# A change to a kernel

A Trainium2 kernel in raw Bass. Each change is traced through the code before it is run; then its result is given, and at the end why.

## The inputs

From the reference program:

~~~python
kernel_name = 'mk_vit_tower_d2_tok_img256_r4_578780'
~~~

The reference program's inputs, by name, type and shape:

~~~text
x: float32 [4, 1, 1024, 64]
L0_tok_d_gamma_batched: float32 [1024, 1024]
L0_tok_Wq: float32 [64, 64]
L0_tok_bq: float32 [64]
L0_tok_Wk: float32 [64, 64]
L0_tok_bk: float32 [64]
L0_tok_Wv: float32 [64, 64]
L0_tok_bv: float32 [64]
L0_tok_Wo: float32 [64, 64]
L0_tok_bo: float32 [64]
L0_tok_prelu_a: float32 []
L0_attn_ln_gamma: float32 [64]
L0_attn_ln_beta: float32 [64]
L0_attn_Wq: float32 [64, 64]
L0_attn_bq: float32 [64]
L0_attn_Wk: float32 [64, 64]
L0_attn_bk: float32 [64]
L0_attn_Wv: float32 [64, 64]
L0_attn_bv: float32 [64]
L0_attn_Wpos: float32 [64, 64]
L0_attn_u_bias: float32 [4, 16]
L0_attn_v_bias: float32 [4, 16]
L0_attn_Wout: float32 [64, 64]
L0_attn_bout: float32 [64]
L0_ffn_ln1_w: float32 [64]
L0_ffn_ln2_w: float32 [64]
L0_ffn_wq: float32 [64, 64]
L0_ffn_wk: float32 [32, 64]
L0_ffn_wv: float32 [32, 64]
L0_ffn_wo: float32 [64, 64]
L0_ffn_router_w: float32 [8, 64]
L0_ffn_w1: float32 [8, 170, 64]
L0_ffn_w2: float32 [8, 64, 170]
L0_ffn_w3: float32 [8, 170, 64]
L1_attn_W: float32 [64, 64]
L1_attn_b: float32 [64]
L1_ffn_Wg: float32 [64, 8]
L1_ffn_bg: float32 [8]
L1_ffn_W1: float32 [8, 64, 256]
L1_ffn_b1: float32 [8, 256]
L1_ffn_W2: float32 [8, 256, 64]
L1_ffn_b2: float32 [8, 64]
~~~

## The kernel

This version passes the check below. Parts that the changes do not touch are left out, as marked.

~~~python
from contextlib import ExitStack
import numpy as np
import concourse.bass as bass
from concourse import mybir
from concourse.alu_op_type import AluOpType as ALU
F32 = mybir.dt.float32
F32R = mybir.dt.float32r
BF16 = mybir.dt.bfloat16
F16 = mybir.dt.float16
I32 = mybir.dt.int32
U32 = mybir.dt.uint32
ACT = mybir.ActivationFunctionType
X = mybir.AxisListType.X
P = 128
B, T, D = 4, 1024, 64
NC = T // P
HALF = 512
H, DH = 4, 16
E = 8
# ... lines 20 to 22 left out
GH = 256
NG = E * GH // P
TOPK = 64
DUP = D // DH
PREP = 3
# ... lines 28 to 36 left out
EXPONENTS = [-0.5, -0.5, 0.5]
POWERS = [(1, 0), (2, 0), (1, 0), (2, 1), (1, 2), (1, 0)]
# ... lines 39 to 47 stand in the diff
        views[name] = tensor[:, at:at + width]
        at += width
# ... lines 50 to 71 left out
def build(nc, t, out):
    with ExitStack() as ctx:
        def sb(name, shape, dt=F32):
            return ctx.enter_context(nc.sbuf_tensor(name, shape, dt))
        sems = {}
        def sem(name):
            if name not in sems:
                sems[name] = ctx.enter_context(nc.semaphore(name))
            return sems[name]
# ... lines 81 to 83 left out
        ident, parts, prelu, b1e = (view[n] for n in ("identity", "parts", "prelu", "b1"))
# ... lines 85 to 88 left out
        projections = sb("projections_sb", [D + 1, sum(w for _, w in PROJECTIONS)])
        view = parts_of(projections, PROJECTIONS)
# ... lines 91 to 99 stand in the diff
        m_lo = region[0:D, LO].rearrange("p (w q n) -> p w q n", w=2, q=NQ)
        m_hi = region[:, HI][:, 0:2 * NQ * P].rearrange("p (w q n) -> p w q n", w=2, q=NQ)
        m_down = region[:, HI][:, 2 * NQ * P:3 * NQ * P].rearrange("p (q n) -> p q n", q=NQ)
        e_lo = region[0:D, 0:NG * P].rearrange("p (q n) -> p q n", q=NG)
# ... lines 104 to 106 left out
        kept = {n: nc.dram_tensor(f"kept_{n}", shape, F32, kind="Internal").ap() for n, shape in
                (("m_lo", (D, 2 * NQ * P)), ("m_hi", (P, 3 * NQ * P)), ("e_lo", (D, NG * P)), ("e_hi", (P, 2 * NG * P)))}
        exponents = sb("exponents", [P, len(EXPONENTS), NC])
# ... lines 110 to 117 stand in the diff
        area = sb("area", [P, 6 * T + 8])
        assert nc.sbuf_base == base + 4 * (6 * T + 8)
        def at(name, offset, shape, dt=F32R):
            return nc.alloc_sbuf_tensor_at(name, shape, dt, offset=base + 4 * offset)
        q1 = at("q1", 0, [P, 2, T + 1])
        q2 = at("q2", 2 * T + 8, [P, 2, T])
        q2_late = at("q2_late", 4 * T + 8, [P, 2, T])
# ... lines 125 to 128 left out
        assert nc.sbuf_base == rounded_at + 8 * HALF
        probs = sb("probs", [P, 2, 4, T])
        probsT_at = -(-nc.sbuf_base // 32) * 32
        probsT = sb("probsT", [P, 2, SPLIT, HALF], F32R)
# ... lines 133 to 147 stand in the diff
        cosb = sb("cosb", [P, 2, T])
        work = sb("work", [P, T])
# ... lines 150 to 168 left out
        S = [ctx.enter_context(nc.psum_tensor(f"scores{i}", [P, T], F32)) for i in range(2)]
        R = [ctx.enter_context(nc.psum_tensor(f"ring{i}", [P, HALF], F32)) for i in range(2)]
        C = [ctx.enter_context(nc.psum_tensor(f"context{i}", [P, HALF], F32)) for i in range(2)]
        def f(ap):
            return ap.bitcast(F32)
# ... lines 174 to 176 left out
        def load_gate(load):
            by_tile = t["gateT"].rearrange("(c p) t -> p c t", p=P)
            load(gate_a[:], by_tile[:, 0:6, :])
            load(cosb[:], by_tile[:, 6:8, :])
        a_q_hi, a_q_lo, a_keys = (stack_a[:, k * T:(k + 1) * T] for k in range(3))
        rounded_wide = rounded[:].rearrange("p a t -> p (a t)")
# ... lines 183 to 189 stand in the diff
        raw_down = raw[:, 2 * NQ * P:2 * NQ * P + NQ * D]
        raw_e = raw[:, 2 * NQ * P + NQ * D:2 * NQ * P + NQ * D + NG * P]
        raw_e_down = work[:]
        e_hi_made = big[:, 6 * T:6 * T + NG * P].bitcast(F32R)
# ... lines 194 to 199 left out
        below = [work[:], nc.alloc_sbuf_tensor_at("below", [P, T], F32, offset=rounded_at)[:]]
        spare = nc.alloc_sbuf_tensor_at("spare", [P, T], F32, offset=xc_at)
        sums, squares, count, seen, low, high, above, missed, edge_low, edge_high, slope, most, least = (
            cut[:, k, :] for k in range(13))
# ... lines 204 to 206 left out
        def half(j):
            return slice(j * HALF, (j + 1) * HALF)
# ... lines 209 to 214 left out
        with nc.Block() as block:
            zeroed, loaded, made = sem("zeroed"), sem("loaded"), sem("made")
# ... lines 217 to 221 left out
            def _(pool):
                for n, (where, value) in enumerate(fills):
                    if n:
                        pool.wait_ge(zeroed, n)
                    nc.gpsimd.memset(where, value).then_inc(zeroed, 1)
# ... lines 227 to 232 left out
            def loader(engine, signal, count):
                def load(dst, src):
                    count[0] += 1
                    engine.dma_start(dst, src).then_inc(signal, 16)
                return load
            @block.sync
            def _(sp):
                load = loader(sp, sem("weights_loaded"), n_weights)
                load(raw[:, 0:2 * NQ * P + NQ * D + NG * P], t["experts_up"])
                load(raw_e_down, t["experts_down"])
                load = loader(sp, loaded, n_loads)
# ... lines 244 to 257 left out
                sp.dma_start(cosb[:], by_tile[:, 6:8, :]).then_inc(sem("first_gate"), 16)
                sp.wait_ge(sem("first_gate"), 32)
# ... lines 260 to 267 stand in the diff
                for dst, src, _ in up_parts:
                    nc.scalar.activation(dst, src, ACT.Copy).then_inc(sem("weights_hi"), 1)
# ... lines 270 to 275 left out
            def _(dve):
                for i, (hi, src, lo) in enumerate(up_parts):
                    dve.wait_ge(sem("weights_hi"), i + 1)
                    nc.vector.tensor_tensor(lo, src[0:D, :], f(hi[0:D, :]), ALU.subtract).then_inc(sem("weights_lo"), 1)
                for i, (dst, src) in enumerate(down_parts):
                    hi, lo = both_halves(dst)
# ... lines 282 to 285 left out
                n = [0]
                def step(ins):
# ... lines 288 to 304 stand in the diff
                    if k < 2:
                        src = wqk_raw[:, 0:D].rearrange("m (g t d) -> m t g d", g=2, t=2)[:, k]
                    else:
                        src = wqk_raw[:, D:D + 2 * DH].rearrange("m (g d) -> m g d", g=2)
                    src = src.rearrange("m g (o d) -> m g o d", o=1)
                    out_ = qk_c[:, k].rearrange("m x (g k d) -> m x g k d", g=2, k=DUP)
                    for x, d0, s0, w in ((0, 0, 0, DH), (1, 0, DH // 2, DH // 2), (1, DH // 2, 0, DH // 2)):
                        step(nc.vector.tensor_copy(out_[:, x, :, :, d0:d0 + w],
# ... lines 313 to 319 stand in the diff
                    step(nc.vector.tensor_copy(hi[:], pe_raw[:, i, :]))
                    for b in range(2):
# ... lines 322 to 335 stand in the diff
                self.name, self.groups, self.causal = name, groups, causal
                self.scores_read = "scores_used" if name == "D" else "probs"
# ... lines 338 to 349 left out
            def wait_slot(self, eng, k):
# ... lines 351 to 353 left out
                if kind == "T":
                    eng.wait_ge(self.s("lo"), self.t_at[(x, j)] + 1)
# ... lines 356 to 364 left out
            def bank(self, *step):
# ... lines 366 to 368 left out
            def tensor(self, pe, scores, values, fix=None, prepare=None, make_values=None, after_scores=None):
                for kind, x, j in self.steps:
                    if after_scores and (kind, x, j) == ("T", 0, 0):
                        after_scores()
                    if kind == "P":
                        self.wait_wide(pe, self.turn[(kind, x, j)])
                        prepare(x, j, self.bank(kind, x, j)).then_inc(self.s("prep"), 1)
                    elif kind == "S":
                        self.wait_wide(pe, self.turn[(kind, x, j)])
                        ins = scores(x)
                        if fix is None:
                            ins.then_inc(self.s("scores"), 1)
                    elif kind == "V":
                        make_values()
                    elif kind == "F":
                        self.wait_slot(pe, self.slot[(kind, x, j)])
                        fix(x, R[self.slot[(kind, x, j)] % 2]).then_inc(self.s("scores"), 1)
                    elif kind == "T":
# ... lines 387 to 390 left out
                        for a in range(w // P, 4):
                            ins = nc.tensor.transpose(R[k % 2][:, chunk(a)], probs[:, x % 2, a, chunk(j)], ident[:])
                        ins.then_inc(self.s("turned"), 1)
# ... lines 394 to 413 left out
            def take_lo(self, dve, x, j):
                m, k, w = self.t_at[(x, j)], self.slot[("T", x, j)], self.width(x, j)
                dve.wait_ge(self.s("hi"), m + 1)
                nc.vector.tensor_tensor(probsT[:, 1, m % SPLIT, w:HALF], R[k % 2][:, w:HALF],
                                        f(probsT[:, 0, m % SPLIT, w:HALF]), ALU.subtract).then_inc(self.s("lo"), 1)
            def n_products(self):
                return len(self.t_at)
        AB = Attend("B", 2 * H, prep=True)
        AC = Attend("C", 2 * H, causal=True)
        AD = Attend("D", 2)
        lasting = set(sems) | {"stored"}
        with nc.Fori(0, B) as seq:
            with nc.Block() as block:
                @block.sync
                def _(sp):
# ... lines 429 to 432 left out
                    for hh in range(H):
                        b = hh % 2
                        copy = lambda dst, src: sp.dma_start(f(dst), f(src)).then_inc(sem("B_copied"), 16)
# ... lines 436 to 463 left out
                def _(pool):
                    def hidden_lo(name, rounds):
                        for n in range(rounds):
# ... lines 467 to 471 left out
                            nc.gpsimd.tensor_tensor(probsT[:, 1, n % SPLIT, :], hidden[:, n % 3, :],
                                                    f(probsT[:, 0, n % SPLIT, :]), ALU.subtract)\
                                .then_inc(sem(f"{name}_lo"), 1)
                    for n, (k, p) in enumerate(POWERS):
                        pool.wait_ge(sem("power_base"), n + 1)
# ... lines 477 to 486 stand in the diff
                                pool.wait_ge(sem("B_prep_dve"), 4 * hh + 2)
                                if hh:
                                    pool.wait_ge(turned, 2 * hh)
                                    pool.wait_ge(sem("B_prep_act"), 3 * hh - 1)
                                nc.gpsimd.tensor_tensor(work[:], cosb[:, 0, :], cosb[:, 1, :], ALU.add).then_inc(turned, 1)
                                pool.wait_ge(turned, 2 * hh + 1)
# ... lines 493 to 498 stand in the diff
                                if m > BY_VECTOR:
                                    pool.wait_ge(sem("D_top"), TOP_ORDER.index(m - 1) + 1)
                                nc.gpsimd.tensor_tensor(spare[:], unread[:, 3 + m - BY_VECTOR, :], probs[:, m // 4, m % 4, :],
                                                        ALU.mult).then_inc(sem("D_below"), 1)
                        for name, power, rounds in (("M", SWIGLU_POWER, 2 * NQ), ("E", len(POWERS) - 1, 2 * NG)):
                            if n == power:
                                if name == "E":
                                    pool.wait_ge(sem("D_products"), AD.n_products())
                                pool.wait_ge(sem("powered"), n + 1)
# ... lines 508 to 511 left out
                def _(pe):
                    mm = nc.tensor.matmul
                    def project(dst, w, src, k, done):
                        for j in range(2):
                            ins = mm(dst(j), w, src[0:k, half(j)], start=True, stop=True)
                        ins.then_inc(done, 1)
                    def by_token(dst, src, w, k, n, done):
                        for c in range(NC):
                            ins = mm(dst[:, c * n:(c + 1) * n], src[0:k, chunk(c)], w, start=True, stop=True)
                        ins.then_inc(done, 1)
                    def up(bank, lo, hi, j):
                        mm(bank, hi, x_stack[:, half(j)], start=True, stop=False)
                        return mm(bank, lo, x_stack[0:D, half(j)], start=False, stop=True)
                    def turn(src, done):
                        for c in range(NC):
                            ins = nc.tensor.transpose(S[0][0:D, chunk(c)], src[:, c, :], ident[:])
                        ins.then_inc(done, 1)
                    def normalise(x):
                        pe.wait_ge(sem(f"{x}_recip"), 1)
                        for i in range(NC):
                            ins = nc.tensor.transpose(S[0][0:D, chunk(i)], work[:, i * D:(i + 1) * D], ident[:])
                        ins.then_inc(sem(f"{x}_spread"), 1)
                    project(lambda j: S[0][:, half(j)], tok_w["q"][:], fm, D + 1, sem("A_q"))
                    project(lambda j: S[1][:, half(j)], tok_w["k"][:], fm, D + 1, sem("A_k"))
                    by_token(R[0], fm, tok_w["v"][:], D + 1, D, sem("A_v"))
                    pe.wait_ge(sem("A_q_hi"), 1)
                    pe.wait_ge(sem("A_split"), 2)
                    for s in range(NC + 1):
                        if s < NC:
                            if s >= 2:
                                pe.wait_ge(sem("A_gated"), s - 1)
                            for j in range(2):
                                mm(S[s % 2][:, half(j)], a_keys[:, chunk(s)], a_q_hi[:, half(j)],
                                   start=True, stop=False)
                                ins = mm(S[s % 2][:, half(j)], a_keys[:, chunk(s)], a_q_lo[:, half(j)],
                                         start=False, stop=True)
                            ins.then_inc(sem("A_scores"), 1)
                        if s >= 1:
# ... lines 550 to 552 left out
                            for j in range(2):
                                ins = mm(C[j][0:D, :], v_tok[:, s - 1, :], probs[:, 0, (s - 1) % 2, half(j)],
                                         start=(s == 1), stop=(s == NC))
                            ins.then_inc(sem("A_products"), 1)
                    pe.wait_ge(sem("A_mix_copied"), 2)
# ... lines 558 to 568 stand in the diff
                           skip_group_check=True)
                        return mm(dst, q2_late[:, b, chunk(i)], k2_late[:, b, j0:j1], start=False, stop=True,
                                  skip_group_check=True)
                    def scores_b(n):
                        hh, i = n // NC, n % NC
                        b, bank = hh % 2, AB.bank("S", n, 0)
                        if i == 0:
                            pe.wait_ge(sem("B_prep_dve"), 4 * (hh + 1))
                            pe.wait_ge(sem("B_prep_act"), 3 * (hh + 1))
# ... lines 578 to 584 stand in the diff
                                mm(bank[:, j0:j1], q1[:, b, chunk(i)], k1[:, j0:j1], start=True, stop=False,
                                   skip_group_check=True)
                                mm(bank[:, j0:j1], q2[:, b, chunk(i)], k2[:, b, j0:j1], start=False, stop=True,
# ... lines 588 to 591 left out
                    def fix_b(n, bank):
                        hh, i = n // NC, n % NC
                        b, j1 = hh % 2, min((i + 1) * P + 2, T)
                        late_scores(bank[:, 0:j1 - i * P], b, i, i * P, j1)
                        return mm(bank[:, 256:256 + j1 - i * P], q2[D:P, b, chunk(i)], k2[D:P, b, i * P:j1],
                                  start=True, stop=True, skip_group_check=True)
                    AB.tensor(pe, scores_b, lambda x, j: v_pad[:, j, x // 2, :], fix_b, prepare_b,
# ... lines 599 to 615 stand in the diff
                    by_token(C[0], fm, wv_c[:], D, 2 * DH, sem("C_v"))
                    for x in range(2):
                        pe.wait_ge(sem("C_rope"), 7 + x)
                        project_c(2, x, [S[x][:, half(j)] for j in range(2)])
# ... lines 620 to 632 left out
                    by_token(R[0], fm2, wo_c[:], D, D, sem("C_out"))
# ... lines 634 to 636 left out
                    by_token(R[0], fm, router[:], D, E, sem("M_logits"))
                    def spread_gates(name):
                        pe.wait_ge(sem(f"{name}_gates"), 1)
                        for c in range(NC):
                            ins = nc.tensor.transpose(C[c // 4][0:E, chunk(c % 4)], gates[:, c, :], ident[:])
                        ins.then_inc(sem(f"{name}_gates_turned"), 1)
# ... lines 643 to 654 left out
                    def sum_by_token(name):
                        for j in range(2):
                            pe.wait_ge(sem(f"{name}_summed"), j + 1)
                            for c in range(4 * j, 4 * j + 4):
                                ins = nc.tensor.transpose(S[0][:, c * D:(c + 1) * D], context_sum[:, chunk(c)], ident[0:D, 0:D])
                        ins.then_inc(sem(f"{name}_by_token"), 1)
                    def gate_and_up(n):
                        if n >= 2:
                            pe.wait_ge(sem("M_hidden"), n - 1)
                        for w, done in enumerate((sem("M_gate"), sem("M_up"))):
                            up(S[n % 2][:, half(w)], m_lo[:, w, n % NQ, :], m_hi[:, w, n % NQ, :], n // NQ).then_inc(done, 1)
# ... lines 666 to 688 left out
                    for c in range(NC):
                        ins = nc.tensor.transpose(S[0][:, chunk(c)], work[:, chunk(c)], ident[:])
# ... lines 691 to 697 left out
                    def scores_d(n):
                        for j in range(2):
                            mm(S[n % 2][:, half(j)], d_stack[:, chunk(n)], d_hi[:, half(j)], start=True, stop=False)
                            ins = mm(S[n % 2][:, half(j)], d_stack[:, chunk(n)], d_lo[:, half(j)],
# ... lines 702 to 705 left out
                    for c in range(NC):
                        ins = nc.tensor.transpose(S[0][:, c * D:(c + 1) * D], context_sum[:, chunk(c)], ident[0:D, 0:D])
# ... lines 708 to 735 left out
                def _(act):
                    fn = nc.scalar.activation
                    def copy(dst, src):
                        return fn(dst, src, ACT.Copy)
                    def softmax_of(att, width):
                        scored = []
                        def exponential():
                            if scored:
                                x = scored.pop()
                                g, a = x // 4, x % 4
                                act.wait_ge(att.s("max"), x + 1)
                                if g >= 2:
                                    act.wait_ge(att.s("turned"), att.t_until(g - 2))
                                w = width(x)
                                fn(probs[:, g % 2, a, 0:w], att.bank("S", x, 0)[:, 0:w], ACT.Exp, bias=nmax[:, x:x + 1],
                                   accum_out=rsum[:, x:x + 1])\
                                    .then_inc(att.s("probs"), 1)
# ... lines 753 to 769 left out
                    copy(a_q_hi, S[0][:]).then_inc(sem("A_q_hi"), 1)
                    act.wait_ge(sem("A_k"), 1)
                    copy(a_k_hi, S[1][:]).then_inc(sem("A_k_hi"), 1)
                    act.wait_ge(sem("A_v"), 1)
                    copy(toks(v_tok[:]), R[0][:]).then_inc(sem("A_v_copied"), 1)
                    act.wait_ge(sem("A_products"), NC)
                    for j in range(2):
                        copy(fm2[0:D, half(j)], C[j][0:D, :]).then_inc(sem("A_mix_copied"), 1)
# ... lines 778 to 783 stand in the diff
                            g = group(hh)
                            copy(v_pad[:, :, hh, hh * DH:(hh + 1) * DH], src[:, :, g * DH:(g + 1) * DH])\
                                .then_inc(sem(f"{x}_v_hi"), 1)
                    turned_due = []
                    def round_turned():
                        if turned_due:
                            hh = turned_due.pop()
                            act.wait_ge(sem("B_prep_pool"), 2 * hh + 1)
                            copy(q1[0:D, hh % 2, 0:T], work[0:D, :]).then_inc(sem("B_prep_act"), 1)
                            if hh:
                                act.wait_ge(sem("B_prep_dve"), 4 * hh)
                            copy(rounded_wide[D:P, :], work[D:P, :]).then_inc(sem("B_prep_act"), 1)
                    def prepare_b(hh, k):
# ... lines 797 to 800 left out
                        elif k == 2:
                            act.wait_ge(sem("B_prep"), PREP * hh + k + 1)
                            act.wait_ge(sem("B_prep_pool"), 2 * hh + 2)
                            copy(rounded_wide, AB.bank("P", hh, k)[:]).then_inc(sem("B_prep_act"), 1)
                    softmax_of(AB, lambda n: T)
                    def context(x):
                        act.wait_ge(sem(f"{x}_products"), {"B": AB, "C": AC, "D": AD}[x].n_products())
                        for j in range(2):
                            copy(context_sum[:, half(j)], C[j][D:P, :]).then_inc(sem(f"{x}_ctx_copied"), 1)
                    context("B")
# ... lines 811 to 816 stand in the diff
                        act.wait_ge(sem("C_rope"), (6, 10, 14)[n])
                        copy(stack_a[:, k * T:(k + 1) * T], work[:]).then_inc(sem("C_rounded"), 1)
# ... lines 819 to 824 left out
                    fn(fm[0:D, :], S[0][0:D, :], ACT.Identity, scale=affine[:, 3:4]).then_inc(sem("M_fm"), 1)
                    fn(x_stack[0:D, :], S[0][0:D, :], ACT.Identity, scale=affine[:, 3:4]).then_inc(sem("M_fm"), 1)
                    act.wait_ge(sem("M_shifted"), 1)
                    fn(gl[:, 1], gl[:, 1], ACT.Exp).then_inc(sem("M_exp"), 1)
                    def gates_hi(name):
                        act.wait_ge(sem(f"{name}_gates_turned"), 1)
                        act.wait_ge(sem(f"{name}_cleared"), 1)
                        for j in range(2):
                            copy(gate_stack[0:E, half(j)], C[j][0:E, :]).then_inc(sem(f"{name}_gates_hi"), 1)
                    def hidden_hi(name, n):
# ... lines 835 to 837 left out
                        copy(probsT[:, 0, n % SPLIT, :], hidden[:, n % 3, :]).then_inc(sem(f"{name}_hi"), 1)
                    def experts_sum(name, per_half):
                        for j in range(2):
                            act.wait_ge(sem(f"{name}_down"), per_half * (j + 1))
                            copy(context_sum[:, half(j)], C[j][D:P, :]).then_inc(sem(f"{name}_sum_copied"), 1)
                    for n in range(2 * NQ + 1):
                        if n < 2 * NQ:
# ... lines 845 to 847 left out
                            fn(activated[:, n % 3, :], S[n % 2][:, half(0)], ACT.Silu).then_inc(sem("M_silu"), 1)
# ... lines 849 to 854 left out
                    copy(fm[0:D, :], S[0][0:D, :]).then_inc(sem("D_fm"), 1)
                    act.wait_ge(sem("D_v"), 1)
                    copy(v_d[:, :, 0:D], R[0][:].rearrange("p (c d) -> p c d", d=D)).then_inc(sem("D_v_hi"), 1)
                    act.wait_ge(sem("D_turned_unit"), 1)
                    copy(d_hi, S[0][:]).then_inc(sem("D_unit_hi"), 1)
# ... lines 860 to 863 left out
                    for x in range(BY_VECTOR, NC):
                        if x == BY_VECTOR:
                            act.wait_ge(AD.s("scores_used"), NC)
                        copy(halved[x], probs[:, x // 4, x % 4, :]).then_inc(sem("D_halved"), 1)
                    for k in range(COUNTS):
                        act.wait_ge(sem("D_threshold"), k + 1)
                        for x in range(BY_VECTOR, NC):
                            if k == 0 and x == BY_VECTOR:
                                act.wait_ge(sem("D_halved"), NC - BY_VECTOR)
                            fn(unread[:, 3 + x - BY_VECTOR, :], halved[x], ACT.Sign, bias=threshold[k % 2][:, x:x + 1],
                               scale=-1.0, accum_out=count[:, x:x + 1]).then_inc(sem("D_signs"), 1)
# ... lines 875 to 907 left out
                def _(dve):
                    v = nc.vector
                    own, n_own = sem("dve_own"), [0]
                    def step(ins):
                        ins.then_inc(own, 1)
                        n_own[0] += 1
                        dve.wait_ge(own, n_own[0])
# ... lines 915 to 919 left out
                        base.then_inc(sem("power_base"), 1)
                        n_powers[0] += 1
                        dve.wait_ge(sem("powered"), n_powers[0])
# ... lines 923 to 935 left out
                        v.tensor_reduce(nmax[:, n:n + 1], att.bank("S", n, 0)[:, 0:width], X, ALU.max, negate=True)\
                            .then_inc(att.s("max"), 1)
                    def normalise(x):
                        att = {"B": AB, "C": AC, "D": AD}[x]
# ... lines 940 to 985 left out
                    def gates_lo(name):
                        for j in range(2):
                            dve.wait_ge(sem(f"{name}_gates_hi"), j + 1)
                            v.tensor_tensor(gate_stack[D // 2:D // 2 + E, half(j)], C[j][0:E, :],
                                            f(gate_stack[0:E, half(j)]), ALU.subtract).then_inc(sem(f"{name}_gates_lo"), 1)
# ... lines 991 to 1001 left out
                    v.tensor_tensor(a_q_lo, S[0][:], f(a_q_hi), ALU.subtract).then_inc(sem("A_split"), 1)
# ... lines 1003 to 1013 left out
                    step(v.tensor_scalar(toks(sq[:]), y, 0.0, prelu[:, 0:1], ALU.min, ALU.mult))
                    dve.wait_ge(sem("stored"), 16 * seq + 16)
                    step(v.scalar_tensor_tensor(toks(h[:]), y, 0.0, toks(sq[:]), ALU.max, ALU.add))
# ... lines 1017 to 1022 stand in the diff
                        if k < 2:
# ... lines 1024 to 1027 left out
                            v.tensor_tensor(cosb[:, k, :], bank[:], (turn_cos, turn_sin)[k][:], ALU.mult).then_inc(done, 1)
                        else:
                            dve.wait_ge(sem("B_prep_act"), 3 * hh + 3)
                            v.scalar_tensor_tensor(q2[D:P, b, :], f(rounded_wide[0:D, :]), parts[0:D, 1:2], bank[0:D, :],
                                                   ALU.mult, ALU.add).then_inc(done, 1)
                            v.scalar_tensor_tensor(k2[D:P, b, :], f(rounded_wide[D:P, :]), parts[D:P, 2:3], bank[D:P, :],
                                                   ALU.mult, ALU.add).then_inc(done, 1)
                    content_due = []
                    for kind, x, j in AB.steps:
# ... lines 1037 to 1043 left out
                        elif kind == "F":
                            i, k, bank = x % NC, AB.slot[("F", x, 0)], AB.bank("S", x, 0)
# ... lines 1046 to 1050 left out
                            v.copy_predicated(bank[:, i * P:i * P + w], next_mask[:, 0:w],
                                              R[k % 2][:, 256:256 + w]).then_inc(AB.s("fixed"), 1)
# ... lines 1053 to 1068 left out
                    def rope_step(ins):
                        ins.then_inc(rope, 1)
                        n_rope[0] += 1
                    dve.wait_ge(sem("C_fm"), 1)
# ... lines 1073 to 1148 left out
                    twice = work[:].rearrange("p (c r d) -> p c r d", c=NC, r=2)
# ... lines 1150 to 1283 left out
                    v.tensor_tensor(gl[:, 1], gl[:, 0], e_bcast(gs[:, 0]), ALU.subtract).then_inc(sem("E_shifted"), 1)
# ... lines 1285 to 1309 left out
def tables():
    div = np.exp(np.arange(0, D, 2, dtype=np.float32) * np.float32(-np.log(10000.0) / D)).astype(np.float64)
    pos = np.arange(T, dtype=np.float64)
# ... lines 1313 to 1321 left out
    i, j = np.arange(P)[:, None], np.arange(P + 1)
    bf16 = mybir.dt.np(BF16)
    rows, of = np.arange(D)[:, None, None], np.arange(NQ)[None, :, None]
# ... lines 1325 to 1331 stand in the diff
            "masks": np.concatenate([j >= i + 2, j == i + 1], 1).astype(np.int32),
            "future": np.where(j[:P] > i, -1e30, 0.0).astype(bf16), "parts": f32(parts), "gate_rows": f32(gate_rows)}
def laid_out(inp):
# ... lines 1335 to 1337 left out
    att = {n: a["L0_attn_" + n] for n in ("ln_gamma", "ln_beta", "Wq", "bq", "Wk", "bk", "Wv", "bv", "Wpos", "u_bias",
                                          "v_bias", "Wout", "bout")}
    ffn = {n: a["L0_ffn_" + n] for n in ("ln1_w", "ln2_w", "wq", "wk", "wv", "wo", "router_w", "w1", "w2", "w3")}
    gelu = {n: a["L1_ffn_" + n] for n in ("Wg", "bg", "W1", "b1", "W2", "b2")}
    none = lambda *shape: np.zeros(shape, np.float32)
    def below(w, b=None):
        return np.concatenate([w, none(1, w.shape[1]) if b is None else b.reshape(1, -1)])
    x = a["x"].reshape(B, T, D).transpose(0, 2, 1)
    r = {"xT": np.concatenate([x, x[-1:]]), "gateT": a["L0_tok_d_gamma_batched"].T, "b2": gelu["b2"]}
    packed = {"tok_q": np.tile(below(tok["Wq"], tok["bq"]), (1, 2)), "tok_k": np.tile(below(tok["Wk"], tok["bk"]), (1, 2)),
# ... lines 1348 to 1350 left out
              "causal_o": below(ffn["wo"].T), "causal_v": below(ffn["wv"].T), "router": below(ffn["router_w"].T),
              "affine": below(np.stack([att["ln_gamma"], att["ln_beta"], ffn["ln1_w"], ffn["ln2_w"]], 1))}
    r["projections"] = np.concatenate([packed[n] for n, _ in PROJECTIONS], 1)
# ... lines 1354 to 1365 stand in the diff
        w = ffn[n].transpose(2, 0, 1)
        rests = none(D, E // 2, 2, D)
        rests[:, :, :, 0:REST] = w[:, :, P:HID].reshape(D, E // 2, 2, REST)
# ... lines 1369 to 1378 left out
def kernel(**inputs):
    from concourse import bacc, bass_utils
    nc = bacc.Bacc("TRN2", target_bir_lowering=False, num_devices=1)
    arrays, aps = {}, {}
    for name, a in laid_out(inputs).items():
        arrays[f"in_{name}"] = a
        aps[name] = nc.dram_tensor(f"in_{name}", a.shape, mybir.dt.from_np(a.dtype), kind="ExternalInput").ap()
# ... lines 1386 to 1389 left out
~~~

## The check

Each version is built for the chip and then run in the instruction-level simulator with its race detector on. The run must end, and the outputs must be finite and agree with the reference within bounds. A version can fail by a data race, a semaphore race, a deadlock, NaN or inf, wrong values, a read of memory that it has not written, or a refusal by the build. The simulator fills memory that was never written with NaN and refuses most reads of bytes that still belong to an earlier tile.

## Change 1, to the kernel above

~~~diff
--- before.py
+++ after.py
@@ -39,9 +39,10 @@
 SWIGLU_POWER, SEARCH_POWER = 2, 4
 INPUTS = ["xT", "gateT", "projections", "columns", "attention_64", "attention_16", "positions", "experts_up",
           "experts_down", "b2", "rot_cos", "rot_sin", "rope_cos", "rope_sin", "masks", "future", "gate_rows"]
+POSW = 5 * D // 2
 PROJECTIONS = [("tok_q", 2 * D), ("tok_k", 2 * D), ("tok_v", D), ("tok_o", D), ("v", D), ("out", D), ("cosine_v", D),
                ("gelu_gate", E), ("causal_o", D), ("causal_v", 2 * DH), ("router", E), ("affine", 4)]
-COLUMNS = [("identity", P), ("parts", 3), ("prelu", 1), ("b1", NG)]
+COLUMNS = [("identity", P), ("parts", 4), ("prelu", 1), ("b1", NG)]
 def parts_of(tensor, packing):
     at, views = 0, {}
     for name, width in packing:
@@ -91,9 +92,9 @@
         tok_w = {n: view["tok_" + n] for n in "qkvo"}
         wv_b, wout_b, w_d, wg_e = (view[n] for n in ("v", "out", "cosine_v", "gelu_gate"))
         wo_c, wv_c, router, affine = (view[n][0:D] for n in ("causal_o", "causal_v", "router", "affine"))
-        posw = sb("posw", [D + 1, H, 4 * D])
-        qkw = sb("qkw", [D + 1, H, 2, D])
-        qk_hi, qk_lo = sb("qk_hi", [P, 3, 2, P], F32R), sb("qk_lo", [D, 3, 2, P], F32R)
+        posw_hi, posw_lo = sb("posw_hi", [P, H, POSW], F32R), sb("posw_lo", [D + 2, H, POSW], F32R)
+        qkw_hi, qkw_lo = sb("qkw_hi", [P, H, 2 * D], F32R), sb("qkw_lo", [D + 2, H, 2 * D], F32R)
+        qk_hi = sb("qk_hi", [P, 3, 2, P], F32R)
         b2e = sb("b2e", [E, D])
         region = sb("region", [P, 2 * NQ * P + 3 * NQ * P], F32R)
         LO, HI = slice(0, 2 * NQ * P), slice(2 * NQ * P, 5 * NQ * P)
@@ -110,8 +111,13 @@
         lowest = sb("lowest", [P, NC, E])
         first_key = sb("first_key", [P, E])
         fm = sb("fm", [D + 1, T])
-        fm2 = sb("fm2", [D + 1, T])
-        context_sum = sb("context_sum", [D, T])
+        fm2_at = -(-nc.sbuf_base // 32) * 32
+        fm2 = sb("fm2", [D + 2, T])
+        ones_stack = nc.alloc_sbuf_tensor_at("ones_stack", [D + 2, T], F32R, offset=fm2_at)
+        halves_at = -(-nc.sbuf_base // 32) * 32
+        halves = sb("halves", [P, T])
+        context_sum = halves[0:D, :]
+        qk_lo = nc.alloc_sbuf_tensor_at("qk_lo", [P, 3, 2, P], F32R, offset=halves_at)[D:P]
         v_d = sb("v_d", [P, NC, P], F32R)
         v_pad = sb("v_pad", [P, NC, H, P], F32R)
         base = -(-nc.sbuf_base // 32) * 32
@@ -133,15 +139,17 @@
         assert nc.sbuf_base == probsT_at + 8 * SPLIT * HALF
         stack_a = probsT[:].rearrange("p a b t -> p (a b t)")
         big = probs[:].rearrange("p a b t -> p (a b t)")
-        at16 = H * (D + 1)
+        at16 = H * (D + 2)
         wqT_b = big[0:DH, 0:at16].rearrange("d (h m) -> d h m", h=H)
         vb16 = big[0:DH, at16:at16 + H]
-        wpos = big[0:DH, at16 + H:at16 + H + H * 4 * D].rearrange("d (h m) -> d h m", h=H)
+        wpos = big[0:DH, at16 + H:at16 + H + H * POSW].rearrange("d (h m) -> d h m", h=H)
         pe_raw = big[:, 3072:3072 + 2 * T].rearrange("p (a t) -> p a t", a=2)
         at64 = 3072 + 2 * T
-        u_row = big[0:D + 1, at64:at64 + D]
-        qk_raw = big[0:D + 1, at64 + D:at64 + 3 * D].rearrange("m (a n) -> m a n", a=2)
+        u_row = big[0:D + 2, at64:at64 + D]
+        qk_raw = big[0:D + 2, at64 + D:at64 + 3 * D].rearrange("m (a n) -> m a n", a=2)
         wqk_raw = big[0:D, at64 + 3 * D:at64 + 4 * D + 2 * DH]
+        at_copies = at64 + 4 * D + 2 * DH
+        qk_copies = big[0:D + 2, at_copies:at_copies + 2 * H * D].rearrange("m (h a n) -> m h a n", h=H, a=2)
         qk_c = context_sum[:, 0:6 * P].rearrange("m (k x n) -> m k x n", k=3, x=2)
         activated, gated, hidden = (big[:, 3 * i * HALF:3 * (i + 1) * HALF].rearrange("p (b t) -> p b t", b=3)
                                     for i in range(3))
@@ -183,7 +191,9 @@
         a_k_hi = rounded_wide
         c_stack = q2[:, 0, :], q2[:, 1, :], q2_late[:, 0, :]
         d_hi, d_lo, d_stack = q1[:, 0, 0:T], q1[:, 1, 0:T], q2_late[:, 1, :]
+        x_hi_below = v_d[D:P].rearrange("p c d -> p (c d)")
         x_stack = rounded[:].rearrange("p a t -> p (a t)")
+        b_stack = v_d[:].rearrange("p c d -> p (c d)")
         gate_stack = v_d[D:P].rearrange("p c d -> p (c d)")
         raw = gate_raw[:]
         raw_up = raw[:, 0:2 * NQ * P]
@@ -260,8 +270,8 @@
             @block.scalar
             def _(act):
                 load = loader(act, loaded, n_loads)
-                load(big[0:DH, 0:at16 + H + H * 4 * D], t["attention_16"])
-                load(big[0:D + 1, at64:at64 + 4 * D + 2 * DH], t["attention_64"])
+                load(big[0:DH, 0:at16 + H + H * POSW], t["attention_16"])
+                load(big[0:D + 2, at64:at_copies], t["attention_64"])
                 load(projections[:], t["projections"])
                 load(columns[:], t["columns"])
                 act.wait_ge(sem("weights_loaded"), 16 * n_weights[0])
@@ -288,17 +298,24 @@
                     ins.then_inc(made, 1)
                     n[0] += 1
                     dve.wait_ge(made, n[0])
-                bqv = wqT_b[:, :, D:D + 1].rearrange("d h o -> d (h o)")
-                step(nc.vector.tensor_tensor(bqv, bqv, vb16, ALU.add))
+                def in_parts(hi, lo, src):
+                    step(nc.vector.tensor_copy(hi[0:D + 2], src))
+                    step(nc.vector.scalar_tensor_tensor(lo, f(hi[0:D + 2]), parts[0:D + 2, 3:4], src, ALU.mult, ALU.add))
+                    step(nc.vector.tensor_copy(hi[D:P], src[0:D]))
+                for i in range(2):
+                    bqv = wqT_b[:, :, D + i:D + i + 1].rearrange("d h o -> d (h o)")
+                    step(nc.vector.tensor_tensor(bqv, bqv, vb16, ALU.add))
                 step(nc.vector.tensor_scalar(wqT_b[:], wqT_b[:], 0.125, None, ALU.mult))
-                step(nc.vector.tensor_tensor(qk_raw[D:D + 1, 0, :], qk_raw[D:D + 1, 0, :], u_row[D:D + 1, :], ALU.add))
+                step(nc.vector.tensor_tensor(qk_raw[D:D + 2, 0, :], qk_raw[D:D + 2, 0, :], u_row[D:D + 2, :], ALU.add))
                 step(nc.vector.tensor_scalar(qk_raw[:, 0, :], qk_raw[:, 0, :], 0.125, None, ALU.mult))
                 for i in range(2):
                     nc.vector.tensor_copy(
-                        qkw[:, :, i, :].rearrange("m h (k d) -> m h k d", k=DUP),
-                        qk_raw[:, i, :].rearrange("m (h o d) -> m h o d", h=H, o=1).to_broadcast([D + 1, H, DUP, DH]))\
+                        qk_copies[:, :, i, :].rearrange("m h (k d) -> m h k d", k=DUP),
+                        qk_raw[:, i, :].rearrange("m (h o d) -> m h o d", h=H, o=1).to_broadcast([D + 2, H, DUP, DH]))\
                         .then_inc(made, 1)
                     n[0] += 1
+                dve.wait_ge(made, n[0])
+                in_parts(qkw_hi[:], qkw_lo[:], qk_copies.rearrange("m h a n -> m h (a n)"))
                 dve.wait_ge(made, n[0])
                 step(nc.vector.tensor_scalar(wqk_raw[:, 0:D], wqk_raw[:, 0:D], 0.25, None, ALU.mult))
                 for k in range(3):
@@ -313,7 +330,7 @@
                                                    src[:, :, :, s0:s0 + w].to_broadcast([D, 2, DUP, w])))
                 step(nc.vector.tensor_copy(qk_hi[0:D], qk_c))
                 step(nc.vector.tensor_copy(qk_hi[D:P], f(qk_hi[0:D])))
-                step(nc.vector.tensor_tensor(qk_lo[:], qk_c, f(qk_hi[0:D]), ALU.subtract))
+                step(nc.vector.tensor_tensor(qk_lo, qk_c, f(qk_hi[0:D]), ALU.subtract))
                 step(nc.vector.tensor_copy(ident_bf[:], ident[:]))
                 step(nc.vector.tensor_copy(region[D:P, 0:NQ * P], big[D:P, 0:NQ * P]))
                 for i, (hi, low) in enumerate(((k1, k2), (k1_late, k2_late))):
@@ -322,14 +339,15 @@
                         step(nc.vector.tensor_tensor(low[0:D, b, :], pe_raw[0:D, i, :], f(hi[0:D, :]), ALU.subtract))
                 for hh in range(H):
                     dve.wait_ge(sem("posw_ready"), hh + 1)
-                    nc.vector.tensor_copy(posw[:, hh, :], R[hh % 2][0:D + 1, 0:4 * D]).then_inc(sem("posw_copied"), 1)
+                    in_parts(posw_hi[:, hh, :], posw_lo[:, hh, :], R[hh % 2][0:D + 2, 0:POSW])
+                    nc.vector.drain().then_inc(sem("posw_copied"), 1)
             @block.tensor
             def _(pe):
-                pe.wait_ge(made, 2)
+                pe.wait_ge(made, 3)
                 for hh in range(H):
                     if hh >= 2:
                         pe.wait_ge(sem("posw_copied"), hh - 1)
-                    nc.tensor.matmul(R[hh % 2][0:D + 1, 0:4 * D], wqT_b[:, hh, :], wpos[:, hh, :],
+                    nc.tensor.matmul(R[hh % 2][0:D + 2, 0:POSW], wqT_b[:, hh, :], wpos[:, hh, :],
                                      start=True, stop=True).then_inc(sem("posw_ready"), 1)
         class Attend:
             def __init__(self, name, groups, causal=False, prep=False):
@@ -477,10 +495,11 @@
                         nc.gpsimd.tensor_tensor(roots[:, 0:k], bases[:, 0:k], exponents[:, p:p + k], ALU.pow)\
                             .then_inc(sem("powered"), 1)
                         if n == 0:
-                            for i, pad in enumerate((f(q1[:, :, T:T + 1]), f(q2_late[0:D, :, T - 1:T]))):
+                            for i, (pad, value) in enumerate(((f(ones_stack[D:D + 2, :]), 1.0), (f(q1[:, :, T:T + 1]), 0.0),
+                                                              (f(q2_late[0:D, :, T - 1:T]), 0.0))):
                                 if i:
                                     pool.wait_ge(sem("padded"), i)
-                                nc.gpsimd.memset(pad, 0.0).then_inc(sem("padded"), 1)
+                                nc.gpsimd.memset(pad, value).then_inc(sem("padded"), 1)
                         if n == 0:
                             turned = sem("B_prep_pool")
                             for hh in range(H):
@@ -493,6 +512,9 @@
                                 pool.wait_ge(sem("B_prep_act"), 3 * hh + 2)
                                 nc.gpsimd.tensor_tensor(q1[D:P, hh % 2, 0:T], work[D:P, :], f(rounded_wide[D:P, :]), ALU.subtract)\
                                     .then_inc(turned, 1)
+                            pool.wait_ge(sem("B_prep"), PREP * H)
+                            pool.wait_ge(sem("padded"), 3)
+                            nc.gpsimd.memset(fm2[D:D + 1, :], 1.0).then_inc(sem("padded"), 1)
                         if n == SEARCH_POWER:
                             for m in range(BY_VECTOR, NC):
                                 pool.wait_ge(sem("D_signs"), (NC - BY_VECTOR) * (COUNTS - 1) + m - BY_VECTOR + 1)
@@ -558,11 +580,14 @@
                     by_token(R[1], fm2, tok_w["o"][:], D + 1, D, sem("A_out"))
                     pe.wait_ge(sem("normalised"), 1)
                     turn(xn, sem("x_turned"))
-                    pe.wait_ge(sem("B_fm"), 1)
+                    pe.wait_ge(sem("B_fm"), 4)
+                    pe.wait_ge(sem("padded"), 1)
                     def prepare_b(hh, k, bank):
-                        w = posw[:, hh, k * P:(k + 1) * P] if k < 2 else qkw[:, hh].rearrange("m a n -> m (a n)")
+                        hi, lo = (qkw_hi, qkw_lo) if k == 2 else (posw_hi, posw_lo)
+                        w = slice(0, P) if k == 2 else slice(k * D // 2, k * D // 2 + P)
                         for j in range(2):
-                            ins = mm(bank[:, half(j)], w, fm[:, half(j)], start=True, stop=True)
+                            mm(bank[:, half(j)], lo[:, hh, w], ones_stack[:, half(j)], start=True, stop=False)
+                            ins = mm(bank[:, half(j)], hi[:, hh, w], b_stack[:, half(j)], start=False, stop=True)
                         return ins
                     def late_scores(dst, b, i, j0, j1):
                         mm(dst, q1[:, b, i * P + 1:(i + 1) * P + 1], k1_late[:, j0:j1], start=True, stop=False,
@@ -578,7 +603,7 @@
                             pe.wait_ge(sem("B_prep_pool"), 2 * (hh + 1))
                             pe.wait_ge(sem("B_copied"), 64 * (hh + 1))
                         if n == 0:
-                            pe.wait_ge(sem("padded"), 2)
+                            pe.wait_ge(sem("padded"), 3)
                         edge = (i + 1) * P
                         for j0, j1 in ((0, min(edge, HALF)), (HALF, edge)):
                             if j1 > j0:
@@ -599,17 +624,20 @@
                               lambda: by_token(C[0], fm, wv_b[:], D + 1, D, sem("B_v")))
                     normalise("B")
                     pe.wait_ge(sem("B_context"), 2)
+                    pe.wait_ge(sem("padded"), 4)
                     by_token(R[0], fm2, wout_b[:], D + 1, D, sem("B_out"))
                     pe.wait_ge(sem("normalised"), 2)
                     turn(xn, sem("x_turned"))
                     def project_c(k, x, banks):
                         for j in range(2):
-                            ins = up(banks[j], qk_lo[:, k, x, :], qk_hi[:, k, x, :], j)
+                            mm(banks[j], qk_lo[:, k, x, :], x_hi_below[:, half(j)], start=True, stop=False)
+                            ins = mm(banks[j], qk_hi[:, k, x, :], x_stack[:, half(j)], start=False, stop=True)
                         ins.then_inc(sem("C_proj"), 1)
+                    pe.wait_ge(sem("C_fm"), 2)
                     pe.wait_ge(sem("C_rope"), 1)
                     project_c(1, 0, [R[j][:] for j in range(2)])
                     project_c(1, 1, [C[j][:] for j in range(2)])
-                    pe.wait_ge(sem("C_fm"), 2)
+                    pe.wait_ge(sem("C_fm"), 3)
                     project_c(0, 0, [S[0][:, half(j)] for j in range(2)])
                     project_c(0, 1, [S[1][:, half(j)] for j in range(2)])
                     pe.wait_ge(sem("C_rope"), 5)
@@ -778,6 +806,8 @@
                     act.wait_ge(sem("x_turned"), 1)
                     fn(fm[0:D, :], S[0][0:D, :], ACT.Identity, bias=affine[:, 1:2], scale=affine[:, 0:1])\
                         .then_inc(sem("B_fm"), 1)
+                    fn(ones_stack[0:D, :], S[0][0:D, :], ACT.Identity, bias=affine[:, 1:2], scale=affine[:, 0:1])\
+                        .then_inc(sem("B_fm"), 1)
                     def values_hi(x, width, group):
                         for hh in range(H):
                             src = C[0][:, 0:NC * width].rearrange("p (c d) -> p c d", d=width)
@@ -811,6 +841,8 @@
                     act.wait_ge(sem("x_turned"), 2)
                     for dst in (x_stack, fm):
                         if dst is fm:
+                            act.wait_ge(sem("C_fm"), 1)
+                            copy(x_hi_below, f(x_stack[0:D, :])).then_inc(sem("C_fm"), 1)
                             act.wait_ge(sem("C_rope"), 1)
                         fn(dst[0:D, :], S[0][0:D, :], ACT.Identity, scale=affine[:, 2:3]).then_inc(sem("C_fm"), 1)
                     for n, k in enumerate((1, 0, 2)):
@@ -1017,6 +1049,12 @@
                     center(h[:])
                     power(root_base(0, 1e-5 * 1e-5, 1.0 + 1e-5))
                     scaled(xn[:], xc[:], roots[:, 0]).then_inc(sem("normalised"), 1)
+                    dve.wait_ge(sem("B_fm"), 1)
+                    x_hi = v.tensor_copy(b_stack[0:D, :], fm[0:D, :])
+                    x_hi.then_inc(sem("B_fm"), 1)
+                    dve.wait_ge(sem("B_fm"), 3)
+                    v.tensor_tensor(b_stack[D:P, :], fm[0:D, :], f(b_stack[0:D, :]), ALU.subtract)\
+                        .then_inc(sem("B_fm"), 1)
                     def prepare_b(hh, k):
                         b, bank, done = hh % 2, AB.bank("P", hh, k), sem("B_prep_dve")
                         dve.wait_ge(sem("B_prep"), PREP * hh + k + 1)
@@ -1325,7 +1363,7 @@
     expert = np.where(of < E, of, 2 * (of - E) + np.arange(P)[None, None, :] // D)
     gate_rows = (rows % (D // 2) == expert).reshape(D, NQ * P)
     copy = np.arange(P) % D // DH
-    parts = -np.stack([np.arange(P) >= D, copy % 2 == 1, copy >= 2], axis=1).astype(np.float32)
+    parts = -np.stack([np.arange(P) >= D, copy % 2 == 1, copy >= 2, np.arange(P) != D], axis=1).astype(np.float32)
     f32 = lambda a: np.ascontiguousarray(a, dtype=np.float32)
     return {"positions": f32(np.tile(np.concatenate([pe_early, pe_late], 1), (2, 1))),
             "rot_cos": f32(rot_cos), "rot_sin": f32(rot_sin), "rope_cos": f32(rope_cos), "rope_sin": f32(rope_sin),
@@ -1354,12 +1392,15 @@
     packed = {"identity": np.eye(P, dtype=np.float32), "parts": tab.pop("parts"),
               "prelu": np.tile(a["L0_tok_prelu_a"].reshape(1, 1), (P, 1)), "b1": gelu["b1"].reshape(NG, P).T}
     r["columns"] = np.concatenate([packed[n] for n, _ in COLUMNS], 1)
-    r["attention_64"] = np.concatenate([below(none(D, D), att["u_bias"]), below(att["Wq"], att["bq"]),
-                                        below(att["Wk"], att["bk"]), below(ffn["wq"].T), below(ffn["wk"].T)], 1)
+    def twice(arrays, axis):
+        whole = np.concatenate(arrays, axis)
+        return np.concatenate([whole, whole[D:D + 1]])
+    r["attention_64"] = twice([below(none(D, D), att["u_bias"]), below(att["Wq"], att["bq"]),
+                       below(att["Wk"], att["bk"]), below(ffn["wq"].T), below(ffn["wk"].T)], 1)
     heads = att["Wq"].T.reshape(H, DH, D)
-    with_bias = np.concatenate([heads, att["bq"].reshape(H, DH, 1)], 2).transpose(1, 0, 2).reshape(DH, -1)
+    with_bias = np.concatenate([heads] + 2 * [att["bq"].reshape(H, DH, 1)], 2).transpose(1, 0, 2).reshape(DH, -1)
     sine, cosine = (att["Wpos"][k::2].T.reshape(H, DH, D // 2) for k in range(2))
-    pos = np.concatenate([sine, cosine] * 2 + [cosine, sine] * 2, 2).transpose(1, 0, 2).reshape(DH, -1)
+    pos = np.concatenate([sine, cosine] * 2 + [sine], 2).transpose(1, 0, 2).reshape(DH, -1)
     r["attention_16"] = np.concatenate([with_bias, att["v_bias"].T, pos], 1)
     ups = []
     for n in ("w1", "w3"):
~~~

### Trace

1. Hunks in order.
- Constants: `POSW` = 160; `parts` gets 4 columns.
- `posw_hi/lo`, `qkw_hi/lo` (F32R) replace `posw`, `qkw`.
- `fm2` grows to 66 rows, aliased by `ones_stack` (F32R); `halves` holds `context_sum` (rows 0:64) and `qk_lo` (rows 64:128).
- `big` views grow to D+2 rows; `qk_copies` is new.
- `x_hi_below` and `b_stack` are new views of `v_d`.
- Loads resized.
- Prologue DVE: `in_parts`, two `bqv` steps, hi/lo splits; `drain` raises `posw_copied`.
- Prologue PE: `made` 3, output [66,160].
- Pool: ones memset first, `padded` now counts to 4.
- PE: `B_fm` 4, `padded` 1/3/4, two-matmul `prepare_b` and `project_c`, `C_fm` 2 and 3.
- ACT: `ones_stack[0:D]` write, `x_hi_below` copy.
- DVE: `b_stack` hi and lo.
- Host tables: `parts`, `twice`, `with_bias`, `pos`.

2. Layout in `big`. `at16` = 264, `vb16` 264:268, `wpos` 268:908, below `pe_raw` at 3072. The host gives 4·66 + 4 + 4·160 = 908 columns. `at64` = 5120, `at_copies` = 5120+256+32 = 5408, and the host gives 64·4+32 = 288 columns on 66 rows. `qk_copies` spans 5408:5920, clear of `e_hi_made` at 6144. The shapes agree.

3. SBUF growth per partition. New: 2·2560 + 2·2048 = 9216 bytes. Removed: `posw` 4096, `qkw` 2048, `qk_lo` 3072 = 9216. `halves` equals the old `context_sum`, 4096. The net is 4 bytes for `parts` plus alignment, so space is no concern.

4. Arithmetic of the split. `pos` is [s,c,s,c,s]; slice 0:128 is s,c,s,c and slice 32:160 is c,s,c,s, the two old blocks. `parts[:,3]` is -1 except row 64, where it is -0. So `lo` rows 0:64 are src−hi, row 64 is the bias rounded on write, and row 65 is the bias remainder. `hi[D:P]` then overwrites rows 64, 65 after the `step` wait on the `lo` instruction. The product is lo·x + bias_hi + bias_lo + hi·x_hi + hi·x_lo, which is complete. `made` 3 covers both `bqv` adds and the 0.125 scale.

5. Prologue PSUM. `in_parts` reads `R[hh % 2]` three times, each followed by `dve.wait_ge(made, n[0])`, then `drain` raises `posw_copied`. The Trainium skill, page "PSUM — Partial Sum Buffer", accepts an increment on a drain as a completion signal. PE at hh=2 waits for 1 and at hh=3 for 2, so each bank is free before reuse. The `scalar_tensor_tensor` has one PSUM input, and its scalar starts at partition 0.

6. `qk_lo` at partitions 64:128. The subtract has both SBUF inputs at partition 0 and only the output at 64, the shape of the new `b_stack[D:P]` subtract too; the page "VectorE: DVE Perf Modes" restricts the inputs only. In `project_c`, `qk_lo` and `x_hi_below` both start at 64, so the row tile matches. The K=64 matmul and the K=128 matmul then accumulate in one bank. The skill warns about different row tiles of one tiling mode; these two have different sizes and overlapping rows, so that warning does not describe them. `context_sum` and `twice` use other partitions or buffers, and `qk_lo` persists.

7. `ones_stack` against `fm2`. Pool's memset follows `pool.wait_ge(sem("power_base"), 1)`. That base follows the DVE's read of `y`, the `A_out` result, whose matmuls are the phase A readers of `fm2` rows 0:65. The ACT write of rows 0:64 follows `x_turned` 1, later still. PE reads after `B_fm` 4 and `padded` 1. Row 64 is rewritten under the name `fm2` after `B_prep` reaches 12, and `B_out` waits for `padded` 4. Row 65 is read only as `ones_stack`. The writer of `fm2[0:D]` in phase B is left out. `scores_b` at n=0 waits for 3, covering both pads. Pool reaches the last memset only after its hh loop, which needs nothing from `B_out`; no cycle forms.

8. `b_stack` and `x_hi_below` in `v_d`. The DVE fills all 128 rows before `B_fm` is complete. `x_hi_below` is written after `x_turned` 2, long after the twelve preps, and the phase D writes follow phase C. The previous trip's readers of `gate_stack` end at the block boundary. `C_fm`: ACT alone raises 1 (`x_stack`), 2 (`x_hi_below`), 3 (`fm`), with its own wait at 1. The DVE wait `dve.wait_ge(sem("C_fm"), 1)` is unchanged. PE waits 2 and 3 match the new count.

9. `B_fm` now has four increments from two engines. ACT: A1, the `fm` write, then A2, the `ones_stack` write, with no wait between them. DVE: D1, the `x_hi` copy after `wait_ge(B_fm, 1)`, and D2, the subtract after `wait_ge(B_fm, 3)`.

10. Which increments meet each wait? Value 1: D1 sits behind this very wait, and A2 is queued behind A1 on ACT, whose queue the PSUM page calls strict FIFO, so A1 meets it. After that, A2 and D1 run on different engines, and no line orders them: value 2 comes from either one. Value 3: D2 sits behind the wait, so only A1, A2 and D1 can count, and 3 means all three have completed. The read of `b_stack[0:D]` is safe. Value 4 means all four, so PE sees `fm`, `ones_stack` and both halves.

11. Is any wait placed at the ambiguous value? The printed waits are 1, 3 and 4. The old code raised `B_fm` once, so an unprinted wait could ask only for 1. At 3 the increment that crosses the threshold is A2 on one schedule and D1 on another, but the set of completed work is the same. The Trainium skill does not say how a race detector treats that case. The hazard it describes is a count filled by the wrong producer, and the total of three available increments excludes that here.

12. Neighbours. A1 and A2 read the same `S[0]` and write different buffers. The next PE write to an `S` bank is prep 0, behind `B_fm` 4, hence after both reads. D1 follows `scaled(xn...)` and shares no bytes with it. No wait was removed; `B_fm` 1 became 4 on PE, which also still covers `by_token(C[0], fm, wv_b...)`.

13. Weighing. No printed access is left unordered, the counts match, and the arithmetic is complete. The riskiest new access is the DVE subtract into `b_stack[D:P]`, on a semaphore fed by two unordered engines; `dve.wait_ge(sem("B_fm"), 3)` closes it because it demands every increment that can exist at that point. Residual risks, in order: that semaphore being flagged, the aliasing of `ones_stack` and `fm2`, and the F32R operand rules. A pass is expected.

Verdict before the run: it passes the check (chance of passing: 62 in 100).

### Result

The version failed with a data race.

~~~text
RaceCondition: Serialization hazard (Pool instruction with Q7 core 4 writing SBUF partitions 64-79 then Pool instruction with Q7 core 0 writing SBUF partitions 64-79): the earlier instruction is Pool instruction #21 and engine Pool is only synchronized with Pool instructions through #19 when the current instruction issues; two Q7 cores both reading, or both writing, the same 16 SBUF partitions at the same time can corrupt data and hang the Pool engine (seen on trn2 hardware). Make the Pool engine wait for the earlier instruction's completion before it issues the current one.
Earlier instruction:
I-340 :  PL TensorTensor wait:S[power_base]>=1 out=[dt.float32@st_set+48:[[64, 128], [1, 8]]] in=[dt.float32@st_set+32:[[64, 128], [1, 8]], dt.float32@exponents_set:[[24, 128], [1, 8]]] op=AluOpType.pow  update:S[powered]++1
Current instruction:
I-341 :  PL Memset out=[dt.float32@ones_stack_49_set+65536:[[1024, 2], [1, 1024]]] mode=Const constant=1065353216  update:S[padded]++1
~~~

## Trying a fix

The earlier instruction, I-340, is the `ALU.pow` into `roots` at `n == 0`. It starts at partition 0 and spans 128, so core 4 writes partitions 64-79. The current one, I-341, is the new memset of `ones_stack[D:D + 2, :]`. It starts at partition 64, where the count of cores begins, so core 0 writes there. Only `if i:` waits, so nothing stands between them at `i == 0`. The old first memset, on `q1`, started at partition 0 and kept the cores aligned; putting `ones_stack` first set the fault off. Pool has to await the power's own count, `powered` 1. The new `fm2[D:D + 1, :]` memset likewise starts at 64, ahead of the next power over 128 partitions. Its ordering likely comes through `B_out`, on left-out lines; a wait for `padded` 4 settles it.

~~~diff
--- before.py
+++ after.py
@@ -496,4 +496,5 @@
                             .then_inc(sem("powered"), 1)
                         if n == 0:
+                            pool.wait_ge(sem("powered"), 1)
                             for i, (pad, value) in enumerate(((f(ones_stack[D:D + 2, :]), 1.0), (f(q1[:, :, T:T + 1]), 0.0),
                                                               (f(q2_late[0:D, :, T - 1:T]), 0.0))):
@@ -516,4 +517,5 @@
                             pool.wait_ge(sem("padded"), 3)
                             nc.gpsimd.memset(fm2[D:D + 1, :], 1.0).then_inc(sem("padded"), 1)
+                            pool.wait_ge(sem("padded"), 4)
                         if n == SEARCH_POWER:
                             for m in range(BY_VECTOR, NC):
~~~

Both waits ask for increments of Pool instructions already issued, so neither can form a cycle, and no count changes. Later increments of `powered` follow the first wait in Pool's order. The other printed crossings, between `work[:]` and `q1[D:P]`, already wait on `turned`. The remaining risk is a second fault that the stop hid, chiefly `b_stack` overwriting left-out fills of `v_d`, or the operands at partition 64. A pass is more likely than not. Chance of passing: 80 in 100.

The patched version passed the check.

The pass confirms the `powered` wait, which cures the fault; the patched version was not run on a chip. The `padded` 4 wait rests on a guess at left-out lines, and no run shows it needed. The sentence on "the other printed crossings" is false: the last `q1[D:P]` subtract has no `turned` wait before the `n == 1` power. Between them the printed lines wait on other semaphores, among them `power_base` and now `padded` 4. The `ones_stack` and `q1` memsets are a crossing too, and they wait on `padded`.

## Why change 1 failed

Two Q7 cores must not write the same 16 partitions at once, even on different tensors. Before the change, the unwaited place held the `q1` memset over 128 partitions from 0, so each core kept the partitions it had in the power. The Trainium skill, page "GPSIMD Engine Reference", says consecutive Pool instructions are no barrier between cores; whether the two meet on a chip depends on timing.

The trace in hindsight. Step 7 visited the memset only for its bytes: "Pool's memset follows `pool.wait_ge(sem("power_base"), 1)`." That wait stands before the power, so it orders nothing between the power and the memset. Step 12, "Neighbours", covered ACT, DVE and PE and skipped Pool.

The waits between successive memsets, `pool.wait_ge(sem("padded"), i)` and `pool.wait_ge(zeroed, n)`, were a hint that neighbours on Pool can need order.

Step 13's "No printed access is left unordered" was therefore wrong, and it ranked the wrong risk first. The two-engine `B_fm` counting stands unchanged in the patched version, and the simulator accepts it. The numbers of steps 2, 3 and 8 to 10 recount correctly.

To carry over. When a Pool instruction is added or reordered, look for an earlier Pool instruction whose operand starts at a different partition, where both read or both write some of the same partitions. Check that Pool has waited, directly or through another engine, until the earlier one is complete, even if their bytes are disjoint. In a loop guarded by `if i:`, check what precedes the first entry.
